# A change to a kernel

A Trainium2 kernel in raw Bass. Each change is traced through the code before it is run; then its result is given, and at the end why.

## The inputs

The reference program's inputs, by name, type and shape:

~~~text
x: float32 [4, 32, 128, 128]
L0_conv_filters: float32 [24, 2, 15, 15]
L0_conv_w1: float32 [32, 768]
L0_conv_b1: float32 [32]
L1_conv_weight: float32 [32, 32, 5, 5]
L2_conv_w1: float32 [32, 128]
L2_conv_b1: float32 [128]
L2_conv_w2: float32 [128, 288]
L2_conv_b2: float32 [288]
L3_conv_weights1: float32 [32, 32, 16, 16]
~~~

## The kernel

This version passes the check below. Parts that the changes do not touch are left out, as marked.

~~~python
import math
from contextlib import ExitStack
import numpy as np
import concourse.bass as bass
from concourse import mybir
from concourse.alu_op_type import AluOpType as ALU
F32 = mybir.dt.float32
F16 = mybir.dt.float16
ACT = mybir.ActivationFunctionType
AX = mybir.AxisListType
ABSMAX = bass.bass_isa.ReduceOp.absmax
B, C, H, W = 4, 32, 128, 128
P = 128
HR, WR = H // 2, W // 2
NPIX = HR * WR
SO = 24
KF = 15
M0 = 4 * SO
TINY = 1e-30
EPS = 1e-5
PADW = WR + 8
ROW = 2 * PADW
PROWS = HR + 7
IMG_RUN = HR * ROW
PLANE = PROWS * ROW + 8
QR = 16
QRUN = QR * ROW
NQ = HR // QR
# ... lines 29 to 34 stand in the diff
K2 = 6
TAPS = 9
TILES = {1: [(i, 7) for i in range(0, 63, 7)] + [(63, 2)],
# ... lines 38 to 56 stand in the diff
TT = NPIX // P
IBAS = 4
INVERSE = [(b, n) for n0, n1 in ((0, IBAS), (IBAS, NCH)) for b in range(B) for n in range(n0, n1)]
def build(nc, xt, xn, fw, w1, lw, v1, v2, w3, w3n, const, basis, ibasis, out):
    es = ExitStack()
    with es:
        def sb(name, shape, dt=F32, stack=es):
            return stack.enter_context(nc.sbuf_tensor(name, shape, dt))
        def sem(name):
            return es.enter_context(nc.semaphore(name))
        X = sb("X", [P, B * NPIX])
# ... lines 68 to 78 left out
        std = sb("std", [P, B])
        rstd = sb("rstd", [P, B])
        shift = sb("shift", [P, B])
# ... lines 82 to 93 stand in the diff
        HL = sb("HL", [P, HR, 2, PADW], F16)
        mv3 = sb("mv3", [P, B, 2])
        zero16 = sb("zero16", [P, P], F16)
# ... lines 97 to 110 stand in the diff
        s0.close()
        s1 = ExitStack()
        t32 = sb("t32", [P, NPIX], F32, s1)
        PH = sb("PH", [P, 2, 2, PR1, PC1], F16, s1)
# ... lines 115 to 143 left out
        xhl = sb("xhl", [P, 2, 2, B * P], F16, s4)
        xT = sb("xT", [P, 2, 2 * B * P], F16, s4)
        s4.close()
        prod = sb("prod", [P, B, C, 2 * C], F32, s3)
        prod0 = sb("prod0", [P, C, 2 * C], F32, s3)
# ... lines 149 to 155 stand in the diff
                for v in [hl_flat[:, 0:4 * CHUNK]]
                + [wload[:, i * 4 * CHUNK:(i + 1) * 4 * CHUNK] for i in range(IBAS - 1)]]
        bas = hl_flat[:, 4 * CHUNK:8 * CHUNK].bitcast(F16).rearrange("p (s h n) -> p s h n", s=4, h=2)
        pc = es.enter_context(nc.psum_tensor("pc", [P, 4, CHUNK], F32))
        py = es.enter_context(nc.psum_tensor("py", [P, 2, CHUNK], F32))
        pn = es.enter_context(nc.psum_tensor("pn", [P, CHUNK], F32))
# ... lines 162 to 168 stand in the diff
        def cc(name):
            at, n = CONST_AT[name]
            return cst[:, at:at + n]
        const_in = sem("const_in")
        xt0_in = [sem(f"xt0_in{h}") for h in range(2)]
        xt_in = sem("xt_in")
        fw_in = sem("fw_in")
        w1_in = sem("w1_in")
        lw_in = sem("lw_in")
        zeros_set = sem("zeros_set")
        zeros_out = sem("zeros_out")
        first_planes = [sem(f"first_planes{i}") for i in range(2)]
        planes_out = sem("planes_out")
# ... lines 182 to 187 stand in the diff
        wall_ready = sem("wall_ready")
        wrec_ready = sem("wrec_ready")
        w1_hi = sem("w1_hi")
        w1_split = sem("w1_split")
# ... lines 192 to 198 stand in the diff
        mag_done = sem("mag_done")
        maghl_done = sem("maghl_done")
        w1x_ready = sem("w1x_ready")
        mixed = sem("mixed")
        group_stat = sem("group_stat")
        x_stat = sem("x_stat")
        mag_hi = sem("mag_hi")
# ... lines 206 to 258 left out
        JOBS = [(1, b) for b in range(B)] + [(2, b) for b in range(B)]
        TILES_BEFORE = [sum(len(TILES[layer]) for layer, _ in JOBS[:k]) for k in range(2 * B + 1)]
        def reflect(engine, rows, link):
# ... lines 262 to 269 left out
            return engine.tensor_copy(rows[:, :, :, WR + 2], rows[:, :, :, 2])
        block = es.enter_context(nc.Block())
        @block.sync
        def _(sp):
            sp.dma_start(fws[:, :, :].rearrange("p g m -> p (g m)"), fw).then_inc(fw_in, 16)
            for h in range(2):
                part = slice(h * NPIX // 2, (h + 1) * NPIX // 2)
# ... lines 277 to 329 stand in the diff
            sp.wait_ge(y_out, NG + 1)
            sp.dma_start(v1s[:, :], v1).then_inc(v_in, 16)
            sp.dma_start(v2s[:, :, :].rearrange("p t m -> p (t m)"), v2).then_inc(v_in, 16)
# ... lines 333 to 338 left out
            for kt in range(2):
                sp.dma_start(WL[:, kt, 0, :], w3[kt]).then_inc(w3_in, 16)
                sp.dma_start(WL[:, kt, 1, :], w3n[kt]).then_inc(w3_in, 16)
# ... lines 342 to 347 left out
            for i, (b, n) in enumerate(INVERSE):
# ... lines 349 to 353 left out
                sp.dma_start(out[:, cols], X[:, cols]).then_inc(saved, 16)
            sp.wait_ge(saved, 16 * len(INVERSE))
        @block.gpsimd
        def _(gp):
            steps = [0]
            def link(ins):
                steps[0] += 1
                ins.then_inc(p_chain, 1)
                gp.wait_ge(p_chain, steps[0])
            nc.gpsimd.memset(zero16[:, :], 0.0).then_inc(zeros_set, 1)
            gp.wait_ge(fmax_ready, 1)
            nc.gpsimd.partition_all_reduce(fall[:, :], fmax[:, :], P, ABSMAX).then_inc(fall_ready, 1)
            for i in range(2):
# ... lines 367 to 372 stand in the diff
                hi = HL[:, :, 0, 4:4 + WR]
                lo = HL[:, :, 1, 4:4 + WR]
                link(nc.gpsimd.tensor_scalar(xb, xb, rstd[:, b:b + 1], shift[:, b:b + 1], ALU.mult, ALU.add))
                if b == 1:
                    for half in range(2):
                        gp.wait_ge(first_planes[half], 64)
                else:
                    gp.wait_ge(planes_out, 64 * (b - 1))
                link(nc.gpsimd.tensor_copy(hi, xb3))
                link(nc.gpsimd.tensor_tensor(lo, xb3, hi, ALU.subtract))
                for a in range(2):
                    for e in range(2):
# ... lines 385 to 393 stand in the diff
            link(nc.gpsimd.tensor_scalar(wl, wl, wrec[:, 1:2], None, ALU.mult))
            link(nc.gpsimd.tensor_copy(flat_h, wl))
            nc.gpsimd.tensor_tensor(lwl[:, :, :].rearrange("p s m -> p (s m)"), wl, flat_h,
                                    ALU.subtract).then_inc(lw_split, 1)
            gp.wait_ge(norm_ready, 3)
            for b in range(2):
                xb = X[:, b * NPIX:(b + 1) * NPIX]
                gp.wait_ge(xn_in[b], 16)
                link(nc.gpsimd.tensor_scalar(xb, xb, rstd[:, b:b + 1], shift[:, b:b + 1], ALU.mult, ALU.add))
                nc.gpsimd.tensor_tensor(xb, xb, xin[b], ALU.add).then_inc(x1_done, 1)
            def low_part(k):
                layer, b = JOBS[k]
                s = k % 2
                if k > 0:
                    gp.wait_ge(hi_done, 2 * (k + 1))
                    nc.gpsimd.tensor_tensor(PH[:, s, 1, 1:1 + HR, 1:1 + WR],
                                            t32[:, :].rearrange("p (r w) -> p r w", w=WR),
                                            PH[:, s, 0, 1:1 + HR, 1:1 + WR], ALU.subtract).then_inc(lo_done, 1)
                rows = PH[:, s, :, :, :]
                if k == 0 or k >= B + 2:
                    return
                if layer == 2:
# ... lines 416 to 418 left out
                    nc.gpsimd.memset(rows[:, :, :, 1 + WR:PC1], 0.0).then_inc(bordered, 1)
                    return
                gp.wait_ge(lo_done, k + 1)
                reflect(nc.gpsimd, rows, link).then_inc(bordered, 1)
            for k in range(2 * B):
                low_part(k)
            gp.wait_ge(w3_in, 64)
# ... lines 426 to 430 left out
            gp.wait_ge(w3max_ready, 1)
            nc.gpsimd.partition_all_reduce(w3all[:, :], w3max[:, :], P, ABSMAX).then_inc(w3all_ready, 1)
            gp.wait_ge(w3rec_ready, 1)
            flat = WW[:, :, :, :, :].rearrange("p k o t i -> p (k o t i)")
            nc.gpsimd.tensor_scalar(flat, flat, w3rec[:, 0:1], 0.5, ALU.mult, ALU.mult).then_inc(ww_ready, 1)
            gp.wait_ge(ww_ready, 1)
            gp.wait_ge(XX_ready, 1)
            for b in range(B):
                nc.gpsimd.tensor_tensor(
                    prod[:, b, :, :], WW[:, 1, :, :, :].rearrange("p o t i -> p o (t i)"),
                    XX[:, 1, b, :, :].rearrange("p t i -> p (t i)").unsqueeze(1).broadcast_to([P, C, 2 * C]),
                    ALU.mult).then_inc(prod_ready, 1)
        @block.scalar
        def _(act):
            def root(j, n):
                act.wait_ge(var_ready, j + 1)
# ... lines 447 to 454 stand in the diff
            act.wait_ge(wrec_ready, 1)
# ... lines 456 to 474 stand in the diff
                                     py[:, :, :].rearrange("p h n -> p (h n)"), ACT.Identity,
                                     bias=cc("b1"), scale=yscale[:, 0:1]).then_inc(y_out, 1)
# ... lines 477 to 534 left out
        def _(ve):
            steps = [0]
            def link(ins):
                steps[0] += 1
                ins.then_inc(v_chain, 1)
                ve.wait_ge(v_chain, steps[0])
# ... lines 541 to 551 left out
            def moments_of(mv, n):
                nc.vector.tensor_copy(mom[:, 0:n, 0], mv[:, 0:n, 0])
                link(nc.vector.tensor_tensor(mom[:, 0:n, 1], mv[:, 0:n, 0], mv[:, 0:n, 0], ALU.mult))
                nc.vector.tensor_tensor(mom[:, 0:n, 1], mom[:, 0:n, 1], mv[:, 0:n, 1], ALU.add).then_inc(moments, 1)
            def finish_norm(j, n, done=None, first=0):
# ... lines 557 to 561 left out
                nc.vector.tensor_scalar(var[:, 0:n], var[:, 0:n], 0.0, EPS, ALU.max, ALU.add).then_inc(var_ready, 1)
# ... lines 563 to 567 left out
                else:
                    ins.then_inc(done, 1)
            nc.vector.memset(zpad[:, :], 0.0).then_inc(zeros_set, 1)
            link(nc.vector.memset(HL[:, :, :, :].rearrange("p r h w -> p (r h w)").bitcast(F32), 0.0))
            ve.wait_ge(fw_in, 16)
            nc.vector.tensor_reduce(fmax[:, :], fws[:, :, :].rearrange("p g (x s) -> p s (g x)", s=SO),
                                    AX.X, ALU.max, apply_absolute_value=True).then_inc(fmax_ready, 1)
            batch_stats(0, xt0_in)
            aggregate(mv, 1)
            moments_of(mv, 1)
# ... lines 578 to 585 stand in the diff
                nc.vector.tensor_tensor(HL[:, rows, 1, 4:4 + WR],
                                        norm0[:, part].rearrange("p (r w) -> p r w", w=WR),
                                        HL[:, rows, 0, 4:4 + WR], ALU.subtract).then_inc(staged, 1)
# ... lines 589 to 622 stand in the diff
            for hi, lo, src in moves:
# ... lines 624 to 630 stand in the diff
            for i, v in enumerate(by_kind(w1max[:, :, :])):
                last = nc.vector.tensor_scalar(v, v, fcol[:, i:i + 1], None, ALU.mult)
            link(last)
            nc.vector.tensor_reduce(wmax[:, 0:1], w1max[:, :, :].rearrange("p q u -> p (q u)"), AX.X,
                                    ALU.max).then_inc(wmax_ready, 1)
            ve.wait_ge(wall_ready, 1)
            link(nc.vector.tensor_scalar(yscale[:, :], wall[:, 0:1], TINY, None, ALU.max))
# ... lines 638 to 676 stand in the diff
                    nc.vector.bn_stats(bst[:, bass.ds(g * 2 + i, 1), :].rearrange("p o s -> p (o s)"),
                                       X[:, bass.ds(g * (2 * CHUNK) + i * CHUNK, CHUNK)]).then_inc(group_stat, 1)
            ve.wait_ge(wrec_ready, 1)
            for i, (hi, lo, w) in enumerate(zip(by_kind(w1hl[:, :, 0, :]), by_kind(w1hl[:, :, 1, :]), by_kind(w1s))):
                ve.wait_ge(w1_hi, i + 1)
                last = nc.vector.scalar_tensor_tensor(lo, w, w1col[:, i:i + 1], hi, ALU.mult, ALU.subtract)
            last.then_inc(w1_split, 1)
            powers(0, 0, 0)
            powers(0, 0, 1)
            split(0, 0, 0)
            powers(0, 0, 2)
# ... lines 688 to 693 stand in the diff
                        if run == 1:
                            for b in range(1, B):
                                nc.vector.bn_stats(
                                    bstx[:, bass.ds(cq + (b - 1) * NCH, 1), :].rearrange("p o s -> p (o s)"),
                                    X[:, bass.ds(cq * CHUNK + b * NPIX, CHUNK)]).then_inc(x_stat, 1)
                    group_stats(g)
                if run == 0:
                    ve.wait_ge(xt_in, 16 * (B - 1) * NCH)
                elif run == 1:
# ... lines 703 to 705 left out
                    ve.wait_ge(lw_in, 16)
# ... lines 707 to 719 left out
                elif run == XSUM + 2:
# ... lines 721 to 723 left out
                    moments_of(mv, 1)
                elif run == XSUM + 3:
# ... lines 726 to 734 stand in the diff
                    powers(g, CQ - 1, s + 3)
            ve.wait_ge(y_out, NG + 1)
            ve.wait_ge(norm_ready, job(0) + 1)
            nc.vector.tensor_scalar(t32[:, :], X[:, 0:NPIX], rstd[:, 0:1], shift[:, 0:1],
                                    ALU.mult, ALU.add).then_inc(hi_done, 1)
            ve.wait_ge(hi_done, 2)
            nc.vector.tensor_tensor(PH[:, 0, 1, 1:1 + HR, 1:1 + WR], t32[:, :].rearrange("p (r w) -> p r w", w=WR),
                                    PH[:, 0, 0, 1:1 + HR, 1:1 + WR], ALU.subtract).then_inc(lo_done, 1)
# ... lines 743 to 748 left out
            def x1(b):
# ... lines 750 to 752 left out
                nc.vector.tensor_tensor(xb, xb, xin[b % 2], ALU.add).then_inc(x1_done, 1)
# ... lines 754 to 762 left out
            def normalise(k):
                ve.wait_ge(hi_done, 2 * k)
                finish_norm(job(k), 1, norm_ready)
                if JOBS[k][0] == 2:
                    ve.wait_ge(norm_ready, job(k) + 1)
                    nc.vector.tensor_scalar(pool[:, 0:1], pn[:, 2:3], rstd[:, 0:1], shift[:, 0:1],
                                            ALU.mult, ALU.add).then_inc(pool_ready, 1)
            def hidden(b):
# ... lines 771 to 773 left out
                nc.vector.tensor_scalar(hid[:, :], pw[:, 8:9], cc("vb1"), 0.0, ALU.add, ALU.max).then_inc(hid_ready, 1)
# ... lines 775 to 795 left out
            def evict(k, i0, i1):
# ... lines 797 to 799 left out
                for i in range(i0, i1):
# ... lines 801 to 805 left out
                    acc = bank(i)[:, 0:n * cols].rearrange("p (r w) -> p r w", w=cols)
                    todo = []
                    for at, size, a, e in parts:
                        lo, hi = max(w0 - a, 0), min(w0 + n - a, HR)
# ... lines 810 to 817 left out
            def x3_stats(k, i):
                at = JOBS[k][1] * NPIX + i * CHUNK
                ve.wait_ge(tile_out, FREE + TILES_BEFORE[k] + i + 2)
                return nc.vector.bn_stats(bst[:, i, :], X[:, at:at + CHUNK])
            for k in range(2 * B):
                tiles = len(TILES[JOBS[k][0]])
# ... lines 824 to 880 left out
            for sgn in range(2):
                tab = sinw if sgn else cosw
                for g in range(4):
                    for kt in range(2):
                        gk = G[:, kt, :].rearrange("p (b c) -> p b c", b=B)
                        acc = pc[:, 2 * sgn + kt, :].rearrange("p (b g c) -> p b g c", b=B, g=4)
# ... lines 887 to 925 left out
            def add(i):
# ... lines 927 to 929 left out
                nc.vector.scalar_tensor_tensor(xc, pc[:, i % 4, :], oscale[:, 0:1], xc,
                                               ALU.mult, ALU.add).then_inc(inv_out, 1)
# ... lines 932 to 939 left out
        def _(pe):
            nc.tensor.sem_inc(conv_done, AHEAD)
            nc.tensor.sem_inc(tile_out, FREE)
            nc.tensor.sem_inc(mixed, 1)
# ... lines 944 to 951 left out
                                           start=True, stop=True)
                ins.then_inc(group_sums, 1)
# ... lines 954 to 1023 stand in the diff
                    for s in range(BODY):
                        step(g, 0, s, first=True)
                    with pe.Fori(1, CQ - 1) as cq:
                        for s in range(BODY):
                            step(g, cq, s)
                    for s in range(BODY):
# ... lines 1030 to 1045 left out
            def window_sum(k, to, row, rows, done=True):
                layer, b = JOBS[k]
                nx, cols = (3, WR + 1) if layer == 1 else (3, WR)
                total, mm = 3 * (K1 if layer == 1 else K2), 0
                for s in range(total // 3):
                    sy, sx = s // nx, s % nx
                    if layer == 1:
                        hi, lo = lwh[:, s, :], lwl[:, s, :]
                    else:
                        hi, lo = W2h[:, b % 2, s, :], W2l[:, b % 2, s, :]
# ... lines 1056 to 1060 left out
            def tiles(k, first, n):
# ... lines 1062 to 1067 left out
                rows, cols = (7, WR + 1) if layer == 1 else (8, WR)
                at = first % 4
                freed = FREE + at + 1 + ((TILES_BEFORE[k - 1] + 4 if k else -6) if first < 4 else TILES_BEFORE[k])
                with pe.Fori(0, n) as i:
                    pe.wait_ge(tile_out, i + freed)
# ... lines 1073 to 1081 left out
            def hidden_sum(b):
# ... lines 1083 to 1085 left out
                nc.tensor.matmul(pw[:, 8:9], v1s[:, :], pool[0:C, 0:1], start=True, stop=True).then_inc(hid_sum, 1)
# ... lines 1087 to 1148 left out
            for i, (b, n) in enumerate(INVERSE):
# ... lines 1150 to 1153 left out
                mm = 0
# ... lines 1155 to 1160 left out
def _const_columns():
    widths = [("group", P), ("channel", P), ("ident", P), ("mirror", 4 * P), ("taps", TAPS * 4 * K2), ("chan", C),
              ("cosw", 8), ("sinw", 8), ("cos", 8), ("sin", 8), ("one", 1), ("b1", 1), ("vb1", 1), ("vb2", TAPS)]
    at, where = 0, {}
# ... lines 1165 to 1168 left out
CONST_AT, CONST_COLS = _const_columns()
# ... lines 1170 to 1199 left out
def _bases():
# ... lines 1201 to 1207 left out
    basis = parts.reshape(2, 4 * P, TT, P).transpose(2, 3, 0, 1).reshape(TT, P, 2 * 4 * P)
    ibasis = parts.reshape(2, 4, P, NCH, CHUNK).transpose(3, 2, 0, 1, 4).reshape(NCH, P, 2 * 4 * CHUNK)
    return np.ascontiguousarray(basis), np.ascontiguousarray(ibasis)
def _phases(v):
    v = v.reshape(B, C, HR, 2, WR, 2).transpose(3, 5, 1, 0, 2, 4)
    return np.ascontiguousarray(v).reshape(P, B * NPIX)
# ... lines 1214 to 1220 stand in the diff
                for e in range(2):
                    dx, dy = i - a, 8 * kt + j - e
                    if 0 <= dx < KF and 0 <= dy < KF:
                        out[p, kt, :, a, e, :] = f[:, :, dy, dx].T
    return out.reshape(P, 4 * M0)
def _mix(w):
# ... lines 1227 to 1242 stand in the diff
    for a in range(2):
        for e in range(2):
            for sy in range(3):
# ... lines 1246 to 1256 left out
def kernel(x, L0_conv_filters, L0_conv_w1, L0_conv_b1, L1_conv_weight, L2_conv_w1, L2_conv_b1, L2_conv_w2,
# ... lines 1258 to 1266 left out
    for name, (at, n) in CONST_AT.items():
# ... lines 1268 to 1270 left out
    arrays = {
# ... lines 1272 to 1277 left out
        "v2": np.ascontiguousarray(np.tile(np.asarray(L2_conv_w2).reshape(P, C, TAPS).transpose(0, 2, 1),
# ... lines 1279 to 1294 left out
~~~

## The check

Each version is built for the chip and then run in the instruction-level simulator with its race detector on. The run must end, and the outputs must be finite and agree with the reference within bounds. A version can fail by a data race, a semaphore race, a deadlock, NaN or inf, wrong values, a read of memory that it has not written, or a refusal by the build. The simulator fills memory that was never written with NaN and refuses most reads of bytes that still belong to an earlier tile.

## Change 1, to the kernel above

~~~diff
--- before.py
+++ after.py
@@ -29,6 +29,7 @@
 NG = B * NQ
 SLOTS = 4
 CQ = C // SLOTS
+HROWS = QR // 2
 CHUNK = 512
 NCH = NPIX // CHUNK
 K1 = 9
@@ -38,19 +39,13 @@
          2: [(i, 8) for i in range(0, 64, 8)] + [(64, 1)]}
 PR1, PC1 = HR + 3, WR + 4
 MODES = 16
-NPAIR = C // 2
-STEPS = 3 * NPAIR
-BODY = 3 * SLOTS // 2
-OUTPUTS = [[[(0, 64)], [(64, 32)]],
-           [[(0, 48), (72, 16)], [(88, 8), (48, 24)]]]
-REACH = [[[0, 1, 2], [2, 3]],
-         [[0, 1, 3], [2, 3]]]
-UNITS = 16
-ROUNDS = [(1, [(0, 0), (0, 1), (0, 2), (1, 2)]),
-          (4, [(2, 0), (2, 1), (2, 2), (3, 2)]),
-          (5, [(1, 0), (1, 1), (4, 0), (4, 1)]),
-          (5, [(3, 0), (3, 1), (5, 0), (5, 1)])]
-MAGS = 5
+PARTS = 3
+BODY = 2 * PARTS
+STEPS = CQ * BODY
+UNITS = 8
+MAGS = 6
+COPIES = 4
+FIRST = (0, 20, HR)
 HALVES = 2
 AHEAD = HALVES * BODY
 FREE = 10
@@ -82,12 +77,11 @@
         fmax = sb("fmax", [P, SO])
         fall = sb("fall", [P, SO])
         frec = sb("frec", [P, SO])
-        frow = sb("frow", [1, 4 * SO])
-        frows = sb("frows", [1, 4, P])
-        fcol = sb("fcol", [P, 4])
+        frows = sb("frows", [1, 2, P])
+        fcol = sb("fcol", [P, 2])
         wmax = sb("wmax", [P, 2])
         w1max = sb("w1max", [P, CQ, UNITS])
-        w1col = sb("w1col", [P, 4])
+        w1col = sb("w1col", [P, 2])
         wall = sb("wall", [P, 2])
         wrec = sb("wrec", [P, 2])
         wload = sb("wload", [P, (IBAS - 1) * 4 * CHUNK])
@@ -97,14 +91,13 @@
         s0 = ExitStack()
         norm0 = sb("norm0", [P, NPIX], F32, s0)
         s0.close()
-        sq = sb("sq", [P, 2, 2, CHUNK], F32, s0)
+        sq = sb("sq", [P, 2, CHUNK], F32, s0)
         power = sb("power", [P, 2, CHUNK], F32, s0)
         mag = sb("mag", [P, 2, CHUNK], F32, s0)
-        powc = sb("powc", [P, 2, CHUNK], F32, s0)
-        mhl = sb("mhl", [P, 2, 6, CHUNK], F16, s0)
-        patch = sb("patch", [P, SLOTS, QR, 2, PADW], F16, s0)
+        mhl = sb("mhl", [P, 2, MAGS, CHUNK], F16, s0)
+        patch = sb("patch", [P, 2, SLOTS, HROWS, 2, PADW], F16, s0)
         fws = sb("fws", [P, 4, M0], F32, s0)
-        fwx = sb("fwx", [P, 2, 2, 384], F16, s0)
+        fwx = sb("fwx", [P, 2, 2, 2, M0], F16, s0)
         w1hl = sb("w1hl", [P, CQ, 2, UNITS * C], F16, s0)
         w1x = sb("w1x", [P, 2, UNITS, C], F16, s0)
         zpad = sb("zpad", [P, PLANE - IMG_RUN - 3 * ROW + 8], F16, s0)
@@ -149,7 +142,7 @@
         s3.close()
         def by_kind(v):
             n = v.shape[2] // UNITS
-            return [v[:, :, u0 * n:u1 * n] for u0, u1 in ((0, 6), (6, 12), (12, 14), (14, 16))]
+            return [v[:, :, u0 * n:u1 * n] for u0, u1 in ((0, 4), (4, 8))]
         hl_flat = HL[:, :, :, :].rearrange("p r h w -> p (r h w)").bitcast(F32)
         xin = [hl_flat[:, 0:NPIX], wload[:, 0:NPIX]]
         ibas = [v.bitcast(F16).rearrange("p (h m n) -> p h m n", h=2, m=4)
@@ -162,7 +155,7 @@
         pw = es.enter_context(nc.psum_tensor("pw", [P, CHUNK], F32))
         w1s = wload[:, 0:CQ * UNITS * C].rearrange("p (q n) -> p q n", q=CQ)
         py16 = py[:, :, :].bitcast(F16)
-        planes = nc.dram_tensor("planes", [P, 4, PLANE], F16)
+        planes = nc.dram_tensor("planes", [P, 4, COPIES, PLANE], F16)
         planes_ap = planes.ap()
         def bank(i):
             return pc[:, i % 4, :] if i < 8 else py[:, i - 8, :]
@@ -182,6 +175,7 @@
         fmax_ready = sem("fmax_ready")
         fall_ready = sem("fall_ready")
         frow_ready = sem("frow_ready")
+        zeros0_out = sem("zeros0_out")
         fcol_ready = sem("fcol_ready")
         fw_split = sem("fw_split")
         wmax_ready = sem("wmax_ready")
@@ -192,7 +186,7 @@
         lw_split = sem("lw_split")
         first_hi = sem("first_hi")
         staged = sem("staged")
-        patch_in = [sem(f"patch_in{i}") for i in range(SLOTS)]
+        patch_in = [sem(f"patch_in{i}") for i in range(2 * SLOTS)]
         conv_done = sem("conv_done")
         square_done = sem("square_done")
         power_done = sem("power_done")
@@ -277,53 +271,67 @@
                 sp.dma_start(X[:, part], xt[:, part]).then_inc(xt0_in[h], 16)
             sp.dma_start(cst[:, :], const).then_inc(const_in, 16)
             sp.dma_start(wload[:, 0:CQ * UNITS * C], w1).then_inc(w1_in, 16)
-            sp.wait_ge(zeros_set, 2)
-            for pr in range(2):
-                for pcol in range(2):
-                    plane = 2 * pr + pcol
-                    top = (4 - pr) * ROW - pcol
-                    end = top + IMG_RUN
-                    sp.dma_start(planes_ap[:, plane, 0:top], zpad[:, 0:top]).then_inc(zeros_out, 16)
-                    sp.dma_start(planes_ap[:, plane, end:PLANE], zpad[:, 0:PLANE - end]).then_inc(zeros_out, 16)
-            for half in range(2):
-                sp.wait_ge(staged, half + 1)
-                rows = slice(half * HR // 2, (half + 1) * HR // 2)
+            def zero_borders(c0, c1, done):
+                for plane in range(4):
+                    top = (4 - plane // 2) * ROW - plane % 2
+                    end = top + IMG_RUN - (COPIES - 1)
+                    for first, n in ((0, top), (end, PLANE - end)):
+                        sp.dma_start(planes_ap[c0:c1, plane, :, first:first + n],
+                                     zpad[c0:c1, 0:n].unsqueeze(1).broadcast_to([c1 - c0, COPIES, n])
+                                     ).then_inc(done, 16)
+            def copies_of(b, plane, at, n):
+                return bass.AP(planes, (b * C * 4 + plane) * COPIES * PLANE + at,
+                               [[4 * COPIES * PLANE, C], [PLANE - 1, COPIES], [1, n]])
+            def stage_first(part):
+                sp.wait_ge(staged, part + 1)
+                r0, r1 = FIRST[part:part + 2]
                 for a in range(2):
                     for e in range(2):
                         plane = 2 * (1 - a) + (1 - e)
-                        at = (3 + a) * ROW - (1 - e) + half * IMG_RUN // 2
                         g = 2 * a + e
-                        sp.dma_start(planes_ap[0:C, plane, at:at + IMG_RUN // 2],
-                                     HL[32 * g:32 * g + 32, rows, :, :].rearrange("p r h w -> p (r h w)")
-                                     ).then_inc(first_planes[half], 16)
-            sp.wait_ge(zeros_out, 16 * 8)
-            for b, q0, q1 in [(0, 0, 1), (0, 1, NQ)] + [(b, 0, NQ) for b in range(1, B)]:
+                        src = HL[32 * g:32 * g + 32, r0:r1, :, :].rearrange("p r h w -> p (r h w)")
+                        sp.dma_start(copies_of(0, plane, (3 + a) * ROW - (1 - e) + r0 * ROW, (r1 - r0) * ROW),
+                                     src.unsqueeze(1).broadcast_to([C, COPIES, (r1 - r0) * ROW])
+                                     ).then_inc(first_planes[part], 16)
+            def patches(b, q, cq):
+                for half in range(2):
+                    sp.wait_ge(conv_done, q * (2 * STEPS) + cq * (2 * BODY) + (2 * (b * NQ * STEPS + PARTS * (half + 1))))
+                    for s in range(SLOTS):
+                        src = bass.AP(planes, cq * (SLOTS * 4 * COPIES * PLANE) + q * QRUN
+                                      + ((b * C + s) * 4 * COPIES * PLANE + half * HROWS * ROW),
+                                      [[PLANE, 4 * COPIES], [ROW, 8], [1, HROWS * ROW]])
+                        sp.dma_start(patch[:, half, s, :, :, :].rearrange("p r h w -> p (r h w)"), src
+                                     ).then_inc(patch_in[half * SLOTS + s], 16)
+            def later_inputs(cq):
+                for later in range(1, B):
+                    sp.dma_start(X[:, bass.ds(cq * CHUNK + later * NPIX, CHUNK)],
+                                 xt[:, bass.ds(cq * CHUNK + later * NPIX, CHUNK)]).then_inc(xt_in, 16)
+            sp.wait_ge(zeros_set, 2)
+            zero_borders(0, C, zeros0_out)
+            sp.wait_ge(zeros0_out, 16 * 8)
+            stage_first(0)
+            sp.wait_ge(first_planes[0], 64)
+            patches(0, 0, 0)
+            stage_first(1)
+            zero_borders(C, P, zeros_out)
+            with sp.Fori(1, CQ) as cq:
+                patches(0, 0, cq)
+                later_inputs(cq)
+            later_inputs(0)
+            sp.wait_ge(w1_split, 1)
+            sp.dma_start(wload[:, 0:K1 * P], lw).then_inc(lw_in, 16)
+            for b, q0 in [(0, 1)] + [(b, 0) for b in range(1, B)]:
                 if b == 0:
-                    sp.wait_ge(first_planes[q0], 64)
+                    sp.wait_ge(first_planes[1], 64)
                 else:
                     sp.wait_ge(planes_out, b * 64)
                 if b == B - 1:
                     sp.dma_start(xin[0], xn[:, 0:NPIX]).then_inc(xn_in[0], 16)
                     sp.wait_ge(lw_split, 1)
                     sp.dma_start(xin[1], xn[:, NPIX:2 * NPIX]).then_inc(xn_in[1], 16)
-                with sp.Fori(q0, q1) as q:
+                with sp.Fori(q0, NQ) as q:
                     with sp.Fori(0, CQ) as cq:
-                        for s in range(SLOTS):
-                            sp.wait_ge(conv_done, q * (HALVES * STEPS) + cq * (HALVES * BODY)
-                                       + (HALVES * (b * NQ * STEPS + 3 * (s // 2 - 1)) + AHEAD))
-                            for plane in range(4):
-                                src = bass.AP(planes, cq * (SLOTS * 4 * PLANE) + q * QRUN
-                                              + ((b * C + s) * 4 * PLANE + plane * PLANE),
-                                              [[ROW, 8], [1, 4], [1, QRUN]])
-                                dst = patch[32 * plane:32 * plane + 32, s, :, :, :].rearrange("p r h w -> p (r h w)")
-                                sp.dma_start(dst, src).then_inc(patch_in[s], 16)
-                        if (b, q0) == (0, 0):
-                            for later in range(1, B):
-                                sp.dma_start(X[:, bass.ds(cq * CHUNK + later * NPIX, CHUNK)],
-                                             xt[:, bass.ds(cq * CHUNK + later * NPIX, CHUNK)]).then_inc(xt_in, 16)
-                if (b, q0) == (0, 0):
-                    sp.wait_ge(w1_split, 1)
-                    sp.dma_start(wload[:, 0:K1 * P], lw).then_inc(lw_in, 16)
+                        patches(b, q, cq)
             for b in range(2, B):
                 sp.wait_ge(x1_done, b - 1)
                 sp.dma_start(xin[b % 2], xn[:, b * NPIX:(b + 1) * NPIX]).then_inc(xn_in[b % 2], 16)
@@ -367,6 +375,7 @@
                 gp.wait_ge(wmax_ready, i + 1)
                 nc.gpsimd.partition_all_reduce(wall[:, i:i + 1], wmax[:, i:i + 1], P, ABSMAX).then_inc(wall_ready, 1)
             gp.wait_ge(norm_ready, 2)
+            gp.wait_ge(zeros_out, 16 * 8)
             for b in range(1, B):
                 xb = X[:, b * NPIX:(b + 1) * NPIX]
                 xb3 = xb.rearrange("p (r w) -> p r w", w=WR)
@@ -385,9 +394,10 @@
                         plane = 2 * (1 - a) + (1 - e)
                         at = (3 + a) * ROW - (1 - e)
                         g = 2 * a + e
-                        gp.dma_start(planes_ap[b * C:(b + 1) * C, plane, at:at + IMG_RUN],
-                                     HL[32 * g:32 * g + 32, :, :, :].rearrange("p r h w -> p (r h w)")
-                                     ).then_inc(planes_out, 16)
+                        to = bass.AP(planes, (b * C * 4 + plane) * COPIES * PLANE + at,
+                                     [[4 * COPIES * PLANE, C], [PLANE - 1, COPIES], [1, IMG_RUN]])
+                        gp.dma_start(to, HL[32 * g:32 * g + 32, :, :, :].rearrange("p r h w -> p (r h w)")
+                                     .unsqueeze(1).broadcast_to([C, COPIES, IMG_RUN])).then_inc(planes_out, 16)
             gp.wait_ge(lw_scale, 1)
             wl = wload[:, 0:K1 * P]
             flat_h = lwh[:, :, :].rearrange("p s m -> p (s m)")
@@ -447,8 +457,8 @@
                 nc.scalar.activation(std[:, 0:n], var[:, 0:n], ACT.Sqrt).then_inc(std_ready, 1)
             root(0, 1)
             act.wait_ge(norm_ready, 1)
-            for half in range(2):
-                rows = slice(half * HR // 2, (half + 1) * HR // 2)
+            for part in range(2):
+                rows = slice(*FIRST[part:part + 2])
                 nc.scalar.activation(HL[:, rows, 0, 4:4 + WR],
                                      X[:, 0:NPIX].rearrange("p (r w) -> p r w", w=WR)[:, rows, :], ACT.Identity,
                                      bias=shift[:, 0:1], scale=rstd[:, 0:1]).then_inc(first_hi, 1)
@@ -456,19 +466,14 @@
             for i, (to, w) in enumerate(zip(by_kind(w1hl[:, :, 0, :]), by_kind(w1s))):
                 nc.scalar.activation(to, w, ACT.Identity, scale=w1col[:, i:i + 1]).then_inc(w1_hi, 1)
             def square(t, k):
-                for i in range(HALVES):
-                    act.wait_ge(conv_done, t * HALVES + (i + 1 + AHEAD))
-                    acc = pc[:, 2 * (k % 2) + i, :]
-                    nc.scalar.activation(sq[:, k % 2, i, :], acc, ACT.Square)
-                    nc.scalar.activation(acc, acc, ACT.Square).then_inc(square_done, 1)
+                act.wait_ge(conv_done, t * 2 + (1 + AHEAD))
+                nc.scalar.activation(sq[:, k % 2, :], pc[:, 2 * (k % 2), :], ACT.Square)
+                act.wait_ge(conv_done, t * 2 + (2 + AHEAD))
+                imag = pc[:, 2 * (k % 2) + 1, :]
+                nc.scalar.activation(imag, imag, ACT.Square).then_inc(square_done, 1)
             def root_of(t, k):
-                if k % BODY == 2:
-                    return
-                act.wait_ge(power_done, t * HALVES + HALVES)
-                if k % BODY == 5:
-                    nc.scalar.activation(powc[:, :, :], powc[:, :, :], ACT.Sqrt).then_inc(mag_done, 1)
-                else:
-                    nc.scalar.activation(mag[:, k % 2, :], power[:, k % 2, :], ACT.Sqrt).then_inc(mag_done, 1)
+                act.wait_ge(power_done, t + 1)
+                nc.scalar.activation(mag[:, k % 2, :], power[:, k % 2, :], ACT.Sqrt).then_inc(mag_done, 1)
             def group_out(g):
                 act.wait_ge(mixed, g * CQ + (CQ + 1))
                 nc.scalar.activation(X[:, bass.ds(g * (2 * CHUNK), 2 * CHUNK)],
@@ -578,8 +583,8 @@
             finish_norm(0, 1, norm_ready)
             ve.wait_ge(norm_ready, 1)
             for half in range(2):
-                rows = slice(half * HR // 2, (half + 1) * HR // 2)
-                part = slice(half * NPIX // 2, (half + 1) * NPIX // 2)
+                rows = slice(*FIRST[half:half + 2])
+                part = slice(FIRST[half] * WR, FIRST[half + 1] * WR)
                 link(nc.vector.tensor_scalar(norm0[:, part], X[:, part], rstd[:, 0:1], shift[:, 0:1],
                                              ALU.mult, ALU.add))
                 ve.wait_ge(first_hi, half + 1)
@@ -589,34 +594,23 @@
             ve.wait_ge(fall_ready, 1)
             link(nc.vector.tensor_scalar(fall[:, :], fall[:, :], TINY, None, ALU.max))
             link(nc.vector.reciprocal(frec[:, :], fall[:, :]))
-            for i in range(4):
-                last = nc.vector.tensor_copy(frow[0:1, i * SO:(i + 1) * SO], fall[0:1, :])
-            link(last)
-            for half in range(2):
-                for c4 in range(2):
-                    n = 32 if c4 else 64
-                    to = frows[0:1, 2 * c4 + half, :].rearrange("o (c m) -> o c m", m=n)
-                    at = 0
-                    for first, run in OUTPUTS[half][c4]:
-                        last = nc.vector.tensor_copy(
-                            to[:, :, at:at + run],
-                            frow[0:1, first:first + run].unsqueeze(1).broadcast_to([1, P // n, run]))
-                        at += run
+            nc.vector.tensor_copy(frows[0:1, 0, :].rearrange("o (c m) -> o c m", m=16),
+                                  fall[0:1, 0:16].unsqueeze(1).broadcast_to([1, 8, 16]))
+            last = nc.vector.tensor_copy(frows[0:1, 1, :].rearrange("o (c m) -> o c m", m=8),
+                                         fall[0:1, 16:SO].unsqueeze(1).broadcast_to([1, 16, 8]))
             last.then_inc(frow_ready, 1)
             link(nc.vector.tensor_tensor(
                 fws[:, :, :].rearrange("p g (x s) -> p (g x) s", s=SO),
                 fws[:, :, :].rearrange("p g (x s) -> p (g x) s", s=SO),
                 frec[:, :].unsqueeze(1).broadcast_to([P, 16, SO]), ALU.mult))
-            fw4 = fws[:, :, :].rearrange("p (k r) m -> p k r m", k=2)
+            fw4 = fws[:, :, :].rearrange("p (k r) (x s) -> p k r x s", k=2, s=SO)
             moves = []
-            for at, (half, c4) in ((0, (0, 0)), (128, (1, 0)), (256, (0, 1)), (320, (1, 1))):
-                n, off = 32 if c4 else 64, 0
-                for first, run in OUTPUTS[half][c4]:
-                    for kt in range(2):
-                        hi, lo = [fwx[:, part, kt, at:at + 2 * n].rearrange("p (r m) -> p r m", r=2)
-                                  [:, :, off:off + run] for part in range(2)]
-                        moves.append((hi, lo, fw4[:, kt, :, first:first + run]))
-                    off += run
+            for kt in range(2):
+                for ri in range(2):
+                    for at, first, n in ((0, 0, 16), (64, 16, 8)):
+                        hi, lo = [fwx[:, part, kt, ri, at:at + 4 * n].rearrange("p (x s) -> p x s", x=4)
+                                  for part in range(2)]
+                        moves.append((hi, lo, fw4[:, kt, ri, :, first:first + n]))
             for hi, lo, src in moves:
                 last = nc.vector.tensor_copy(hi, src)
             link(last)
@@ -624,7 +618,7 @@
                 last = nc.vector.tensor_tensor(lo, src, hi, ALU.subtract)
             last.then_inc(fw_split, 1)
             ve.wait_ge(fcol_ready, 1)
-            link(nc.vector.tensor_copy(fcol[:, :], pw[:, 0:4]))
+            link(nc.vector.tensor_copy(fcol[:, :], pw[:, 0:2]))
             ve.wait_ge(w1_in, 16)
             link(nc.vector.tensor_reduce(w1max[:, :, :], w1s.rearrange("p q (u m) -> p q u m", m=C), AX.X, ALU.max,
                                          apply_absolute_value=True))
@@ -638,39 +632,22 @@
             link(nc.vector.reciprocal(wrec[:, 0:1], yscale[:, :]))
             nc.vector.tensor_scalar(w1col[:, :], fcol[:, :], wrec[:, 0:1], None, ALU.mult).then_inc(wrec_ready, 1)
             def powers(g, cq, k):
-                for i in range(HALVES):
-                    ve.wait_ge(square_done, g * (HALVES * STEPS) + cq * (HALVES * BODY) + (HALVES * k + i + 1))
-                    acc = pc[:, 2 * (k % 2) + i, :]
-                    squares = sq[:, k % 2, i, :]
-                    if k % 3 < 2:
-                        last = nc.vector.tensor_tensor(power[64 * i:64 * i + 64, k % 2, :], acc[0:64, :],
-                                                       squares[64:128, :], ALU.add)
-                    else:
-                        for j in range(2):
-                            ch = 2 * (k // 3 % 2) + j
-                            last = nc.vector.tensor_tensor(powc[32 * ch:32 * ch + 32, i, :], acc[64 * j:64 * j + 32, :],
-                                                           squares[64 * j + 32:64 * j + 64, :], ALU.add)
-                    last.then_inc(power_done, 1)
+                ve.wait_ge(square_done, g * STEPS + cq * BODY + (k + 1))
+                nc.vector.tensor_tensor(power[:, k % 2, :], pc[:, 2 * (k % 2) + 1, :], sq[:, k % 2, :],
+                                        ALU.add).then_inc(power_done, 1)
             def split(g, cq, k):
-                body = g * CQ + cq
-                if k % BODY == 2:
-                    ve.wait_ge(mixed, body + 1)
-                    nc.vector.tensor_copy(w1x[:, :, :, :].rearrange("p h u m -> p (h u m)"),
-                                          w1hl[:, bass.ds(cq, 1), :, :].rearrange("p o h n -> p (o h n)")
-                                          ).then_inc(w1x_ready, 1)
-                    return
-                if k % BODY == 1:
-                    ve.wait_ge(mixed, body + 1)
-                if k % BODY == 5:
-                    src, tile, n = powc[:, :, :], 4, 2
-                else:
-                    src, tile, n = mag[:, k % 2:k % 2 + 1, :], k % BODY // 3 * 2 + k % 3, 1
-                done = body * MAGS + (k // BODY * MAGS + (1, 2, 0, 3, 4, 5)[k % BODY])
+                tile = k % BODY
+                done = g * STEPS + cq * BODY + (k + 1)
                 ve.wait_ge(mag_done, done)
-                nc.vector.tensor_copy(mhl[:, 0, tile:tile + n, :], src).then_inc(mag_hi, 1)
+                nc.vector.tensor_copy(mhl[:, 0, tile, :], mag[:, k % 2, :]).then_inc(mag_hi, 1)
                 ve.wait_ge(mag_hi, done)
-                nc.vector.tensor_tensor(mhl[:, 1, tile:tile + n, :], src, mhl[:, 0, tile:tile + n, :],
+                nc.vector.tensor_tensor(mhl[:, 1, tile, :], mag[:, k % 2, :], mhl[:, 0, tile, :],
                                         ALU.subtract).then_inc(maghl_done, 1)
+            def mixing_weights(g, cq):
+                ve.wait_ge(mixed, g * CQ + cq + 1)
+                nc.vector.tensor_copy(w1x[:, :, :, :].rearrange("p h u m -> p (h u m)"),
+                                      w1hl[:, bass.ds(cq, 1), :, :].rearrange("p o h n -> p (o h n)")
+                                      ).then_inc(w1x_ready, 1)
             def group_stats(g):
                 ve.wait_ge(y_out, g + 2)
                 for i in range(2):
@@ -688,6 +665,7 @@
             for run, (g0, g1) in enumerate(RUNS):
                 with ve.Fori(g0, g1) as g:
                     with ve.Fori(0, CQ) as cq:
+                        mixing_weights(g, cq)
                         for s in range(BODY):
                             split(g, cq, s + 1)
                             powers(g, cq, s + 3)
@@ -726,9 +704,11 @@
                     finish_norm(job(0), 1, norm_ready)
             g = NG - 1
             with ve.Fori(0, CQ - 1) as cq:
+                mixing_weights(g, cq)
                 for s in range(BODY):
                     split(g, cq, s + 1)
                     powers(g, cq, s + 3)
+            mixing_weights(g, CQ - 1)
             for s in range(BODY - 1):
                 split(g, CQ - 1, s + 1)
                 if s < BODY - 3:
@@ -954,70 +934,57 @@
             pe.wait_ge(const_in, 16)
             stats(0, 1)
             pe.wait_ge(frow_ready, 1)
-            for i in range(4):
+            for i in range(2):
                 last = nc.tensor.matmul(pw[:, i:i + 1], frows[0:1, i, :], cc("one")[0:1, :], start=True, stop=True)
             last.then_inc(fcol_ready, 1)
             pe.wait_ge(fw_split, 1)
             pe.wait_ge(zeros_set, 2)
-            def reached(rounds):
-                return {(t % 2, REACH[t % 2][t // 4][i]) for _, products in rounds for t, i in products}
-            def conv(k, quad, freed=None):
-                pair, kind = k // 3, k % 3
-                slot = [(2 * pair + j) % SLOTS for j in range(2)]
-                if kind == 0:
-                    for j in range(2):
-                        pe.wait_ge(patch_in[slot[j]], quad * 64 + 64)
-                for i in range(HALVES):
-                    if freed is not None:
-                        pe.wait_ge(power_done, freed + (i + 1))
-                    if kind < 2:
-                        tiles = [(0, P, slot[i], kind, 128 * kind)]
-                    else:
-                        tiles = [(64 * j, 64, slot[j], i, 256 + 64 * i) for j in range(2)]
+            def conv(k, body, freed=None):
+                half, part = k // PARTS % 2, k % PARTS
+                if part == 0:
+                    for s in range(SLOTS):
+                        pe.wait_ge(patch_in[half * SLOTS + s], body * 16 + 16)
+                if freed is not None:
+                    pe.wait_ge(power_done, freed)
+                for ri in range(2):
                     mm = 0
                     for kt in range(2):
                         for wt, h in ((0, 0), (0, 1), (1, 0)):
-                            for at, n, sl, half, w in tiles:
+                            for s in range(SLOTS):
                                 last = nc.tensor.matmul(
-                                    pc[at:at + n, 2 * (k % 2) + i, :], fwx[:, wt, kt, w:w + n],
-                                    patch[:, sl, 8 * half:8 * half + 8, h, 4 * kt:4 * kt + WR],
-                                    start=(mm == 0), stop=(mm == 5))
+                                    pc[32 * s:32 * s + 32, 2 * (k % 2) + ri, :],
+                                    fwx[:, wt, kt, ri, 32 * part:32 * part + 32],
+                                    patch[:, half, s, :, h, 4 * kt:4 * kt + WR], start=(mm == 0), stop=(mm == 5))
                             mm += 1
                     last.then_inc(conv_done, 1)
             def mix(g, cq, k, first=False, final=False):
-                body = g * CQ + cq
+                half, part = k // PARTS, k % PARTS
+                if part == 0:
+                    return
                 if first and k == 1:
                     pe.wait_ge(y_out, g + 1)
                 if k == 1:
-                    pe.wait_ge(w1x_ready, body + 1)
-                if k in (1, 4, 5):
-                    pe.wait_ge(maghl_done, body * MAGS + {1: 2, 4: 4, 5: 5}[k])
-                for r, (step, products) in enumerate(ROUNDS):
-                    if step != k:
-                        continue
-                    for wt, h in ((0, 0), (0, 1), (1, 0)):
-                        for tile, i in products:
-                            half, c4 = tile % 2, tile // 4
-                            phase = REACH[half][c4][i]
-                            unit = 12 + 2 * half + i if c4 else 6 * half + 3 * (tile // 2) + i
-                            opens = first and (half, phase) not in reached(ROUNDS[:r])
-                            closes = final and (half, phase) not in reached(ROUNDS[r + 1:])
-                            last = nc.tensor.matmul(py[32 * phase:32 * phase + 32, half, :], w1x[:, wt, unit, :],
-                                                    mhl[:, h, tile, :], start=opens and wt == h == 0,
-                                                    stop=closes and wt == 1)
-                if k == 5:
+                    pe.wait_ge(w1x_ready, g * CQ + cq + 1)
+                pe.wait_ge(maghl_done, g * STEPS + cq * BODY + (k + 1))
+                for wt, h in ((0, 0), (0, 1), (1, 0)):
+                    for phase in range(4):
+                        tile = 3 * half + (2 if part == 2 else phase // 2)
+                        unit = 4 * (part - 1) + phase
+                        last = nc.tensor.matmul(py[32 * phase:32 * phase + 32, half, :], w1x[:, wt, unit, :],
+                                                mhl[:, h, tile, :], start=first and part == 1 and wt == h == 0,
+                                                stop=final and part == 2 and wt == 1)
+                if k == BODY - 1:
                     last.then_inc(mixed, 1)
             def zeros(to, start, stop):
                 return nc.tensor.matmul(to, zero16[:, :], zero16[:, :].unsqueeze(1).broadcast_to([P, 4, P]),
                                         start=start, stop=stop)
             def step(g, cq, s, ahead=True, first=False, final=False):
                 if ahead:
-                    conv(s + 3, g * CQ + cq + (s + 3) // BODY,
-                         g * (HALVES * STEPS) + cq * (HALVES * BODY) + HALVES * (s + 1))
+                    conv(s + 3, g * CQ + cq + (s + 3) // BODY, g * STEPS + cq * BODY + (s + 2))
                 mix(g, cq, s, first, final)
             conv(0, 0)
             conv(1, 0)
-            conv(2, 0, 0)
+            conv(2, 0, 1)
             pe.wait_ge(w1_split, 1)
             for run, (g0, g1) in enumerate(RUNS):
                 with pe.Fori(g0, g1) as g:
@@ -1214,7 +1181,7 @@
 def _filters(f):
     out = np.zeros((P, 2, 2, 2, 2, SO), f.dtype)
     for p in range(P):
-        i2, plane, j2 = p // 4 % 8, p // 32, p % 4
+        i2, plane, j2 = p % 8, p // 32, p // 8 % 4
         i, j = 2 * i2 + plane // 2, 2 * j2 + plane % 2
         for kt in range(2):
             for a in range(2):
@@ -1227,16 +1194,16 @@
     one = np.zeros((C, 4, SO, 4, C), w.dtype)
     for g in range(4):
         one[:, g, :, g, :] = w.reshape(C, C, SO).transpose(1, 2, 0)
-    one = one.reshape(CQ, SLOTS, M0, 4, C)
+    one = one.reshape(CQ, SLOTS, 4, SO, 4, C)
     out = np.empty((P, CQ, UNITS, C), w.dtype)
-    unit = 0
-    for channels, half, c4 in [(slice(2 * p, 2 * p + 2), half, 0) for half in range(2) for p in range(2)] + \
-            [(slice(0, 4), half, 1) for half in range(2)]:
-        outputs = np.concatenate([np.arange(first, first + n) for first, n in OUTPUTS[half][c4]])
-        rows = one[:, channels][:, :, outputs].reshape(CQ, P, 4, C)
-        for phase in REACH[half][c4]:
-            out[:, :, unit] = rows[:, :, phase].transpose(1, 0, 2)
-            unit += 1
+    for unit in range(UNITS):
+        phase = unit % 4
+        if unit < 4:
+            first = 2 * (phase // 2)
+            rows = one[:, :, first:first + 2, 0:16, phase]
+        else:
+            rows = one[:, :, :, 16:SO, phase]
+        out[:, :, unit] = rows.reshape(CQ, P, C).transpose(1, 0, 2)
     return out.reshape(P, CQ * UNITS * C)
 def _blocks(w):
     out = np.zeros((2, 2, C, 3, 3, 2, 2, C), w.dtype)
~~~

### Trace

1. The hunks in order.
- Constants: `PARTS = 3`, `BODY = 6`, `STEPS = CQ * BODY` = 48, `UNITS = 8`, `MAGS = 6`, `COPIES = 4`, `FIRST = (0, 20, HR)`, `HROWS = 8`.
- SBUF: `frow` and `powc` go; `frows`, `fcol`, `w1col`, `sq`, `fwx` shrink; `patch` becomes `[P, 2, SLOTS, HROWS, 2, PADW]`.
- `by_kind`: two kinds. DRAM `planes` becomes `[P, 4, COPIES, PLANE]`.
- Semaphores: `zeros0_out` is new, and there are eight `patch_in`.
- sync: zeroing, first staging, patch loads, `later_inputs` and the `lw` load are rewritten.
- gpsimd: a wait on `zeros_out`, and copied plane stores.
- scalar: `FIRST` rows, one `square_done` and one sqrt per step.
- vector: staging parts, `frows`, `moves`, `powers`, `split`, new `mixing_weights`.
- tensor: `conv`, `mix`, `step`.
- host: `_filters` and `_mix` orders.

2. Space. `patch` is 2·4·8·144·2 = 18432 bytes, as the old 4·16·144·2. `sq` loses 4096, `powc` 4096, `fwx` goes from 3072 to 1536, and `w1hl` halves. `mhl` stays at six tiles. `wload` needs 8·8·32 = 2048 words and has 6144. There is no growth in SBUF.

3. Patch layout. Source pattern `[[PLANE, 16], [ROW, 8], [1, 1152]]` gives partition (plane·4 + copy)·8 + i2. `_filters` uses `p % 8, p // 32, p // 8 % 4`, which agrees. Copy c is written with step `PLANE - 1`, so its position x holds plane data x + c, replacing the old `[1, 4]` step. The largest read is 3·2304 + 1152 + 7·144 + 1152 = 10224, below `PLANE` = 71·144 + 8 = 10232.

4. Border zeros. For copy c, data covers [top − c, top − c + 9216). Zeros cover [0, top) and [top + 9213, 10232). These overlap the data by up to three elements, so zeros must land first. Image 0 has `sp.wait_ge(zeros0_out, 16 * 8)` for eight DMAs; later images have `gp.wait_ge(zeros_out, 16 * 8)` ahead of the gpsimd stores. `zpad` has 10232 − 9216 − 432 + 8 = 592 elements; the largest uses are 576 and 10232 − 9644 = 588. Every border is covered and ordered.

5. Patch slot reuse. `conv_done` starts at 12 and rises by 2 a step. Body 0 waits for 6 and 12, already met. Body 1, half 0, waits for 18, which is steps 0 to 2 done, the readers of half 0; half 1 waits for 24, after steps 3 to 5. The last body of group 0 (cq = 7) waits for 90 and 96. Each `patch_in` gets 16 per body, and `conv` waits for `body * 16 + 16`. Only one DMA per semaphore is in flight. The slots are safe.

6. Do `patches(0, 0, 0)` and the Fori over `cq` 1 to 7 read only rows that the wait `sp.wait_ge(first_planes[0], 64)` covers? `stage_first(0)` stores rows 0 to 19, 20·144 = 2880 elements, at (3 + a)·144 − (1 − e) − c. For a = 0, e = 0 that is [431 − c, 3311 − c); for a = 0, e = 1 it is [432 − c, 3312 − c).
   Half 0 reads [0, 2160). Half 1 with i2 = 7 starts at 1152 + 1008 = 2160 and runs 1152, so it reads through 3311. Copy 3 of the first plane ends at 3307, so positions 3308 to 3311 are read but belong to part 1. Copy 0 of that plane misses 3311. Planes with a = 1 end at 3452 or later and are safe.

7. Does anything order those elements? The code is `patches(0, 0, 0)` followed by `stage_first(1)`. The latter waits only for `staged` at 2, which vector raises regardless of the patch DMAs. No wait on `patch_in` stands between. The part 1 store for copy 3 begins at 431 + 2880 − 3 = 3308, exactly the bytes in question. The Fori reads for cq ≥ 1 follow the store without a wait on `first_planes[1]`; that wait comes only before `(0, 1)`. The Trainium skill's DMA page says that DMAs on one queue or engine are not ordered against each other and that the completion semaphore is the ordering available. So a DRAM read and a DRAM write of the same elements are unordered.
   The removed code issued 32-row halves: part 0 ended at 431 + 4608 = 5039, above its largest read of 3315, so the overlap is new.

8. Would the stray values be used? Index 1148 of a run is row 7, low half, column 140 − 72 = 68. `conv` reads `4 * kt:4 * kt + WR`, columns 0 to 67. Columns 68 to 71 are never multiplied, so neither NaN nor wrong sums follow. The first read may also carry never-written DRAM bytes into `patch`, a secondary concern of the same fault.

9. PSUM steps. `conv` writes quadrant s of bank 2(k%2)+ri; each s opens its own quadrant, and the PSUM page's clear reaches only the bank and quadrants written. Step t + 3 waits for `g * STEPS + cq * BODY + (s + 2)`, the powers of step s + 1 in the same banks; `conv(2, 0, 1)` waits for step 0. `mix` opens at part 1, per phase quadrant and half bank, and closes at part 2.

10. Vector chain. `split` of k = 6 rewrites tile 0 before the next `mixed` wait. It needs `mag_done` for step 6, hence conv 6, issued on tensor after `mix` k = 1 had read tile 0; MATMULs complete in program order, so this closes. `mixing_weights` for body n needs mix k = 5 of body n − 1, which needs split 5, issued earlier. No cycle appears. `powers` takes one PSUM and one SBUF input, which is legal.

11. Weights. Parts 0 and 1 hold two 16-wide phases, part 2 four 8-wide ones; `_mix` rows are (slot, phase, filter), and `frows` repeats 8×16 and 16×8. These agree. `xt_in` gets 7·3 + 3 = 24 DMAs, matching `16 * (B - 1) * NCH`.

12. Forecast. The arithmetic, capacity and engine handshakes hold. The one fault is the 20-row first part: it falls up to four elements short of the first group's reads, whose bytes `stage_first(1)` writes with nothing ordering the two. It is present on every schedule. Values would stay right since the columns are unused, so a data race on DRAM `planes` is expected, with a report of never-written bytes the next candidate.

Verdict before the run: it fails with a data race (chance of passing: 24 in 100).

### Result

The version produced NaN or inf.

~~~text
NonfiniteError: planes has 16 nan elements, 0.010850694444444444%
~~~

## Trying a fix

Step 6 found this fault. The message's 16 NaN in `planes` are 10 from the a = 0, e = 0 plane's four copies (1, 2, 3, 4) and 6 from e = 1 (0, 1, 2, 3). The percentage matches one 16·8·1152 = 147456-element read. Part 0 needs row 20.

~~~diff
--- before.py
+++ after.py
@@ -46,5 +46,5 @@
 MAGS = 6
 COPIES = 4
-FIRST = (0, 20, HR)
+FIRST = (0, 21, HR)
 HALVES = 2
 AHEAD = HALVES * BODY
~~~

With 21 rows the shortest copy ends at 431 + 3024 - 3 = 3452, beyond the last read element 3311, and part 1 starts at 3452 or later, so neither unwritten bytes nor the unordered overlap remain. Scalar, vector and sync all take their rows from `FIRST`, so they move together and no semaphore count or space total changes. The remaining risk is a second fault in the rewritten handshakes or weight layouts that this early stop hid. Chance of passing: 83 in 100.

The patched version passed the check.

The run confirms that a 21-row first part passes the check; the patched version was not run on a chip. The patch cures the fault: part 0 now holds all that the first group's loads read, and part 1 stores none of those elements. It gives up no part of the change; only one row moves from the second part to the first. No printed line shows another place to mend.

## Why change 1 failed

The deciding rule comes from the message and the simulator's NaN fill: the elements that a DMA reads from DRAM must have been written and be finite, whether or not a later operand uses them. `zero_borders` does not cover the missing positions, and `stage_first(1)`, which would fill them, is issued only after `patches(0, 0, 0)`. Before the change, the 32-row first half protected these reads.

Only the checker objects to the values: the bytes land in low-half columns 68 to 71 of a patch's last row, while `4 * kt:4 * kt + WR` stops at column 67. On a chip stale values there would go unused (not run).

The trace in hindsight. Step 6 found the exact elements, but the ranking failed. Step 8 said "neither NaN nor wrong sums follow", assuming that bytes must reach a matmul before NaN counts. The finite check fell on the DMA's own source, `planes`. Step 8 then called the unwritten read "a secondary concern", and step 12 put it behind the race. The printed order settles it: body 0's half 1 waits for `conv_done` 12, already met by `AHEAD`, and `stage_first(1)` is issued only after those DMAs. Counting the missing elements over all planes and copies would have given the total.

Step 7's unordered read and store of the same elements follows from the code and the DMA page, but no run reported it. The patched version lacks it, since part 1's stores begin at 3452 or later and later groups wait for `first_planes[1]`.

To carry over. When a staged load is split so that reads start after the first part, compare the last element of the widest read with the end of every shifted copy. In this simulator, unwritten source bytes fail at the DMA even if no later operand uses them.
